# Retiming of the batch pipeline: pointwise PSUM banks, high-half copies, block evictions and the waits before the first attention update

A Trainium2 kernel in raw Bass, reviewed for correctness before it was run.

## The reference

~~~python
import numpy as np
import jax
import jax.numpy as jnp
def _softmax(x, axis=-1):
    return jax.nn.softmax(x, axis=axis)
def _gelu(x):
    return jax.nn.gelu(x, approximate=True)
def _silu(x):
    return jax.nn.silu(x)
def _sigmoid(x):
    return jax.nn.sigmoid(x)
def _layernorm(x, axis=-1, eps=1e-5):
    m = jnp.mean(x, axis=axis, keepdims=True)
    v = jnp.var(x, axis=axis, keepdims=True)
    return (x - m) / jnp.sqrt(v + eps)
def _scatter_add(tgt, idx, src, axis=0):
    return tgt.at[idx].add(src)
def _segment_sum(src, seg, n):
    return jax.ops.segment_sum(src, seg, n)
kernel_name = 'mk_conv_preact_d2_conv_nchw512_f8c2ad'
def setup_inputs(seed: int = 0):
    np.random.seed(seed)
    _w = jnp.asarray
    def _rec_inputs():
        import jax
        import jax.numpy as jnp
        _gk = jax.random.key(seed)
        x = -0.000125 + 0.9999 * jax.random.normal(jax.random.fold_in(_gk, 1), (16, 512, 64, 64), jnp.float32)
        return x
    x = _rec_inputs()
    def _L0_conv_setup():
        import jax, jax.numpy as jnp
        import numpy as np
        NUM_STAGES = 3
        EPS = 1e-06
        def _l2norm(x, axis):
            return x / (EPS + jnp.linalg.norm(x, axis=axis, keepdims=True))
        def _l1norm(x, axis):
            return x / (EPS + jnp.sum(x, axis=axis, keepdims=True))
        key = jax.random.key(seed)
        k1, k2 = jax.random.split(key)
        B, C, H, W, K = (16, 512, 64, 64, 64)
        feats = jax.random.normal(k1, (B, C, H, W), dtype=jnp.float32)
        bases = jax.random.normal(k2, (1, C, K), dtype=jnp.float32) * np.sqrt(2.0 / K)
        return {'feats': feats, 'bases': bases}
    _L0_conv_all = _L0_conv_setup()
    _L0_conv_in = {k: v for k, v in _L0_conv_all.items() if k in ('bases', )}
    del _L0_conv_all
    def _L1_conv_setup():
        import jax, jax.numpy as jnp
        import numpy as np
        from jax import lax
        EPS = 1e-05
        DW_THRESH = 4.0
        PW_THRESH = 0.001
        C_IN = 512
        C_OUT = 512
        def _bn(x, g, b, m, v):
            inv = g * lax.rsqrt(v + EPS)
            return x * inv[None, :, None, None] + (b - m * inv)[None, :, None, None]
        def _prune(x, thresh):
            amax = jnp.max(jnp.abs(x), axis=(2, 3), keepdims=True)
            return jnp.where(amax < thresh, jnp.zeros_like(x), x)
        key = jax.random.key(seed)
        ks = jax.random.split(key, 8)
        B, H, W = (64, 28, 28)
        x = jax.random.normal(ks[0], (B, C_IN, H, W), dtype=jnp.float32)
        dw_w = jax.random.normal(ks[1], (C_IN, 1, 3, 3), dtype=jnp.float32) * 0.1
        dw_b = jax.random.normal(ks[2], (C_IN,), dtype=jnp.float32) * 0.1
        bn1_g = jnp.ones((C_IN,), jnp.float32)
        bn1_b = jnp.zeros((C_IN,), jnp.float32)
        bn1_m = jnp.zeros((C_IN,), jnp.float32)
        bn1_v = jnp.ones((C_IN,), jnp.float32)
        pw_w = jax.random.normal(ks[3], (C_OUT, C_IN, 1, 1), dtype=jnp.float32) * 0.05
        pw_b = jax.random.normal(ks[4], (C_OUT,), dtype=jnp.float32) * 0.1
        bn2_g = jnp.ones((C_OUT,), jnp.float32)
        bn2_b = jnp.zeros((C_OUT,), jnp.float32)
        bn2_m = jnp.zeros((C_OUT,), jnp.float32)
        bn2_v = jnp.ones((C_OUT,), jnp.float32)
        return dict(x=x, dw_w=dw_w, dw_b=dw_b, bn1_g=bn1_g, bn1_b=bn1_b, bn1_m=bn1_m, bn1_v=bn1_v, pw_w=pw_w, pw_b=pw_b, bn2_g=bn2_g, bn2_b=bn2_b, bn2_m=bn2_m, bn2_v=bn2_v)
    _L1_conv_all = _L1_conv_setup()
    _L1_conv_in = {k: v for k, v in _L1_conv_all.items() if k in ('dw_w', 'dw_b', 'bn1_g', 'bn1_b', 'bn1_m', 'bn1_v', 'pw_w', 'pw_b', 'bn2_g', 'bn2_b', 'bn2_m', 'bn2_v', )}
    del _L1_conv_all
    return {
        "x": x,
        "L0_conv_bases": _L0_conv_in["bases"],
        "L1_conv_dw_w": _L1_conv_in["dw_w"],
        "L1_conv_dw_b": _L1_conv_in["dw_b"],
        "L1_conv_bn1_g": _L1_conv_in["bn1_g"],
        "L1_conv_bn1_b": _L1_conv_in["bn1_b"],
        "L1_conv_bn1_m": _L1_conv_in["bn1_m"],
        "L1_conv_bn1_v": _L1_conv_in["bn1_v"],
        "L1_conv_pw_w": _L1_conv_in["pw_w"],
        "L1_conv_pw_b": _L1_conv_in["pw_b"],
        "L1_conv_bn2_g": _L1_conv_in["bn2_g"],
        "L1_conv_bn2_b": _L1_conv_in["bn2_b"],
        "L1_conv_bn2_m": _L1_conv_in["bn2_m"],
        "L1_conv_bn2_v": _L1_conv_in["bn2_v"],
    }
def reference(x, L0_conv_bases, L1_conv_dw_w, L1_conv_dw_b, L1_conv_bn1_g, L1_conv_bn1_b, L1_conv_bn1_m, L1_conv_bn1_v, L1_conv_pw_w, L1_conv_pw_b, L1_conv_bn2_g, L1_conv_bn2_b, L1_conv_bn2_m, L1_conv_bn2_v):
    import jax
    import jax.numpy as jnp
    def _L0_conv_ref(feats, bases):
        import jax, jax.numpy as jnp
        import numpy as np
        NUM_STAGES = 3
        EPS = 1e-06
        def _l2norm(x, axis):
            return x / (EPS + jnp.linalg.norm(x, axis=axis, keepdims=True))
        def _l1norm(x, axis):
            return x / (EPS + jnp.sum(x, axis=axis, keepdims=True))
        B, C, H, W = feats.shape
        f = feats.reshape(B, C, H * W)
        b = _l2norm(bases, axis=1)
        b = jnp.broadcast_to(b, (B, C, b.shape[2]))
        attention = None
        for _ in range(NUM_STAGES):
            attention = jnp.einsum('bcn,bck->bnk', f, b)
            attention = jax.nn.softmax(attention, axis=2)
            attention_normed = _l1norm(attention, axis=1)
            b = jnp.einsum('bcn,bnk->bck', f, attention_normed)
            b = _l2norm(b, axis=1)
        b = jax.lax.stop_gradient(b)
        attention = jax.lax.stop_gradient(attention)
        feats_recon = jnp.einsum('bck,bnk->bcn', b, attention)
        return feats_recon.reshape(B, C, H, W)
    def _L1_conv_ref(x, dw_w, dw_b, bn1_g, bn1_b, bn1_m, bn1_v, pw_w, pw_b, bn2_g, bn2_b, bn2_m, bn2_v):
        import jax, jax.numpy as jnp
        import numpy as np
        from jax import lax
        EPS = 1e-05
        DW_THRESH = 4.0
        PW_THRESH = 0.001
        C_IN = 512
        C_OUT = 512
        def _bn(x, g, b, m, v):
            inv = g * lax.rsqrt(v + EPS)
            return x * inv[None, :, None, None] + (b - m * inv)[None, :, None, None]
        def _prune(x, thresh):
            amax = jnp.max(jnp.abs(x), axis=(2, 3), keepdims=True)
            return jnp.where(amax < thresh, jnp.zeros_like(x), x)
        dn = ('NCHW', 'OIHW', 'NCHW')
        h = lax.conv_general_dilated(x, dw_w, window_strides=(1, 1), padding=((1, 1), (1, 1)), feature_group_count=C_IN, dimension_numbers=dn)
        h = h + dw_b[None, :, None, None]
        h = jax.nn.relu(_bn(h, bn1_g, bn1_b, bn1_m, bn1_v))
        h = _prune(h, DW_THRESH)
        h = lax.conv_general_dilated(h, pw_w, window_strides=(1, 1), padding=((0, 0), (0, 0)), dimension_numbers=dn)
        h = h + pw_b[None, :, None, None]
        h = jax.nn.relu(_bn(h, bn2_g, bn2_b, bn2_m, bn2_v))
        h = _prune(h, PW_THRESH)
        return h
    def _gn(v, G=32, eps=1e-5):
        B_, C_, H_, W_ = v.shape
        g = v.reshape(B_, G, C_ // G, H_, W_)
        m = jnp.mean(g, axis=(2, 3, 4), keepdims=True)
        s = jnp.var(g, axis=(2, 3, 4), keepdims=True)
        return ((g - m) / jnp.sqrt(s + eps)).reshape(v.shape)
    def _ln_c(v, eps=1e-6):
        m = jnp.mean(v, axis=1, keepdims=True)
        s = jnp.var(v, axis=1, keepdims=True)
        return (v - m) / jnp.sqrt(s + eps)
    def _ln_t(v, eps=1e-5):
        m = jnp.mean(v, axis=-1, keepdims=True)
        s = jnp.var(v, axis=-1, keepdims=True)
        return (v - m) / jnp.sqrt(s + eps)
    def _to_tokens(v):
        B_, C_, H_, W_ = v.shape
        return v.reshape(B_, C_, H_ * W_).transpose(0, 2, 1)
    def _from_tokens(t, like):
        B_, C_, H_, W_ = like.shape
        return t.transpose(0, 2, 1).reshape(B_, C_, H_, W_)
    x = x + _L0_conv_ref(_gn(x), L0_conv_bases)
    x = x + _L1_conv_ref(_gn(x), L1_conv_dw_w, L1_conv_dw_b, L1_conv_bn1_g, L1_conv_bn1_b, L1_conv_bn1_m, L1_conv_bn1_v, L1_conv_pw_w, L1_conv_pw_b, L1_conv_bn2_g, L1_conv_bn2_b, L1_conv_bn2_m, L1_conv_bn2_v)
    return x
_drawn_inputs = setup_inputs
def setup_inputs(seed=0):
    import zlib
    import numpy as np
    out = dict(_drawn_inputs(seed))
    spreads = {'L1_conv_bn1_g': (1.0, 0.2),
     'L1_conv_bn1_b': (0.0, 0.1),
     'L1_conv_bn1_m': (0.0, 0.1),
     'L1_conv_bn1_v': (1.0, 0.2),
     'L1_conv_bn2_g': (1.0, 0.6),
     'L1_conv_bn2_b': (0.0, 0.1),
     'L1_conv_bn2_m': (0.0, 0.1),
     'L1_conv_bn2_v': (1.0, 0.6)}
    factors = {'L0_conv_bases': 4.246}
    for name, (base, spread) in spreads.items():
        noise = np.random.default_rng([zlib.crc32(name.encode()), seed]).standard_normal(out[name].shape)
        drawn = base * np.exp(spread * noise) if base else spread * noise
        out[name] = jnp.asarray(drawn.astype(out[name].dtype))
    for name, factor in factors.items():
        out[name] = (out[name] * factor).astype(out[name].dtype)
    return out
~~~

## The kernel before

This version passed the check below.

Parts that the change does not touch are left out, as marked.

~~~python
from contextlib import ExitStack
import numpy as np
import concourse.bass as bass
from concourse import mybir
F32 = mybir.dt.float32
F16 = mybir.dt.float16
ALU = mybir.AluOpType
ACT = mybir.ActivationFunctionType
AX = mybir.AxisListType
P = 128
GROUP = 16
STAGES = 3
EPS_NORM = 1e-6
EPS_GN = 1e-5
EPS_BN = 1e-5
DW_THRESH = 4.0
PW_THRESH = 0.001
BASE_SCALE = 2.0 ** 10
ATTN_SCALE = 2.0 ** 14
PW_SCALE = 2.0 ** 6
PE_TAPS = 4
ROWS = 16
MM = 512
# ... lines 24 to 27 left out
):
    B, C, HH, WW = x.shape
    K = bases.shape[2]
    N = HH * WW
    T = C // P
    NT = N // P
    GRP = MM // K
    NG = NT // GRP
    NC = N // MM
    NR = HH // ROWS
    CH = ROWS * WW
    LOP = N // 4
    PW = WW + 2
    DVE_TAPS = 9 - PE_TAPS
    INV_N = 1.0 / N
    BLOCKS = [(i % 2, i // 2) for i in range(NT // 2)] + [(t, i) for t in (2, 3) for i in range(NT // 4)]
    EARLY = NT // 2
    EV_OWNER = ['v' if e in (0, 1, 3, 5, 8, 9, 12, 13, 15, 16, 18, 20, 23, 25, 27, 29, 31) else 'a' for e in range(NT)]
    AHEAD = NC - 1
    EV_DVE = EV_OWNER.count('v')
    EV_NTH = [EV_OWNER[:e + 1].count(EV_OWNER[e]) for e in range(NT)]
    assert C == 512 and K == 64 and CH == 2 * MM and T == 4
    xv = x.rearrange("b (t p) h w -> b t p (h w)", p=P)
    ov = out.rearrange("b (t p) h w -> b t p (h w)", p=P)
    w_dram = nc.dram_tensor("pw_split", [P, T * 2 * C], F16, kind="Internal").ap()
    with ExitStack() as ctx:
        def sb(name, shape, dt):
            return ctx.enter_context(nc.sbuf_tensor(name, shape, dt))
        step_of = {}
        def sem(name, per, unit=1):
            s = ctx.enter_context(nc.semaphore(name))
# ... lines 59 to 64 left out
        feat16 = feat[:].rearrange("p t n -> p (t n)").bitcast(F16).rearrange("p (t s n) -> p t s n", t=T, s=2)
        pix = sb("pix", [P, NT * 2 * C], F16)
        featT = pix[:].rearrange("p (i s c) -> p i s c", s=2, c=C)
        hid = pix[:].rearrange("p (j t s m) -> p j t s m", t=T, s=2, m=MM)
        stage = sb("stage", [P, N], F32)
        pad = sb("pad", [P, (HH + 2) * PW], F32)
# ... lines 71 to 74 left out
        aT = att16[:, N:2 * N].rearrange("p (i n) -> p i n", n=P)
        pix32 = pix[:].bitcast(F32).rearrange("p (j t m) -> p j t m", t=T, m=MM)
        stage16 = stage[:].bitcast(F16).rearrange("p (s n) -> p s n", s=2)
        halves = [feat16[:, t] for t in range(T - 1)] + [stage16]
        x_st = [stage[:], pad[:, 0:N], stage[:], pad[:, 0:N]]
        res = att
        w16 = sb("w16", [P, T, 2, C], F16)
        diag = sb("diag", [P, 2, PE_TAPS, P], F32)
        upd = diag[:].rearrange("p a b c -> p (a b c)")[:, 0:C]
        base = diag[:].rearrange("p a b c -> p (a b c)")[:, C:2 * C]
        work = sb("work", [P, 4, MM], F32)
        logit = [work[:, i, :].rearrange("p (i k) -> p i k", k=K) for i in range(2)]
        attn = [work[:, 2 + i, :].rearrange("p (i k) -> p i k", k=K) for i in range(2)]
# ... lines 88 to 100 left out
        bn_s = sb("bn_s", [P, NC, 6], F32)
        mv, dev, gm, var_a, s_a, nb_a = col(2, 2), col(4), col(5, 2), col(7), col(8), col(9)
        mx, sm, ri = col(12, GRP), col(20, GRP), col(28, GRP)
        n2, rt, den = col(37), col(38), col(39)
        sums, sm1, nmg, sq, var_c, s_c, nb_c = (
            [col(o + i * w, w) for i in range(T)]
            for o, w in ((80, NC), (140, 1), (144, 1), (148, 1), (152, 1), (156, 1), (160, 1)))
        hov = [col(40 + i * NR, NR) for i in range(2)]
        rov = [col(124 + i * NC, NC) for i in range(2)]
        hm1 = col(58)
        mask1 = col(60, T)
        rm1, mask2 = col(68), col(69)
        prm = sb("prm", [P, 10, T], F32)
        DWB, G1, B1, M1, V1, PWB, G2, B2, M2, V2 = range(10)
        taps = sb("taps", [P, T, 9], F32)
        c1 = sb("c1", [P, T], F32)
        i2 = sb("i2", [P, T], F32)
        c2 = sb("c2", [P, T], F32)
        banks = ctx.enter_context(nc.psum_tensor("banks", [P, 8, MM], F32))
        lg_ps = [banks[:, g, :].rearrange("p (i k) -> p i k", k=K) for g in range(4)]
        dw_ps = [banks[:, 2 * i:2 * i + 2, :].rearrange("p a (h w) -> p (a h) w", w=WW) for i in range(3)]
        mm_ps = [banks[:, i, :] for i in range(6)]
        up_ps = banks[:, 6, :]
        rc_ps = banks[:, 6, :]
        up_t = banks[:, 6, 0:T * K].rearrange("p (t k) -> p t k", k=K)
        tr_ps = [banks[:, 4 + i, :].bitcast(F16) for i in range(3)]
        pw_ps = [banks[:, i, :] for i in (2, 3, 0, 1)]
        sum_ps = banks[:, 7, 0:1]
        st_ps = banks[:, 7, 0:2]
        sd_ps = banks[:, 7, 2:3]
        prm_in = sem("prm_in", 1, 16)
        w_in = sem("w_in", 1, 16)
        bas_in = sem("bas_in", 1, 16)
        const_ok = sem("const_ok", 1)
        setup_p = sem("setup_p", 1)
        setup_v = sem("setup_v", 1)
        setup_a = sem("setup_a", 1)
        setup_t = sem("setup_t", 1)
        w_saved = sem("w_saved", 1, 16)
        gate = ctx.enter_context(nc.semaphore("gate"))
        x_in = [sem(f"x_in{t}", 1, 16) for t in range(T)]
        a_stat = sem("a_stat", T)
        a_gm = sem("a_gm", T)
        a_dev = sem("a_dev", T)
        a_gv = sem("a_gv", T)
        a_var = sem("a_var", T)
        a_pow = sem("a_pow", T)
        a_nb = sem("a_nb", T)
        a_norm = sem("a_norm", T)
        a_hi = sem("a_hi", 2 * T)
        a_lov = sem("a_lov", T)
        a_lop = sem("a_lop", T)
        bns_ok = sem("bns_ok", T)
        gmc_ok = sem("gmc_ok", T)
        dif_ok = sem("dif_ok", T)
        trx_ok = sem("trx_ok", NT)
        evv_ok = sem("evv_ok", EV_DVE)
        eva_ok = sem("eva_ok", NT - EV_DVE)
        lg_ok = sem("lg_ok", STAGES * NG)
        sub_ok = sem("sub_ok", STAGES * NG)
# ... lines 161 to 199 left out
        hov_ok = sem("hov_ok", T * NR)
        h32_ok = sem("h32_ok", T * NR)
        hhi_ok = sem("hhi_ok", T * NR)
        hlo_ok = sem("hlo_ok", T * NR)
# ... lines 204 to 213 left out
        SETUP_V = 13 + 4 * T
# ... lines 215 to 219 left out
        def _(sp):
# ... lines 221 to 226 left out
            def body(b, last):
                for t in range(T):
# ... lines 229 to 236 left out
                    if t == 0:
                        sp.dma_start(w16[:].rearrange("p t s c -> p (t s c)"), w_dram).then_inc(wl_in, 16)
                if not last:
                    sp.wait_ge(x1_ok, nth(x1_ok, b, T * NC))
# ... lines 241 to 243 left out
                for u in range(T):
# ... lines 245 to 247 left out
                    if not last and u < 2:
                        load_x(b + 1, u + 2)
            for i, a in enumerate((dw_b, bn1_g, bn1_b, bn1_m, bn1_v, pw_b, bn2_g, bn2_b, bn2_m, bn2_v)):
                sp.dma_start(prm_rows[i * T:(i + 1) * T, :], a.rearrange("(t p) -> t p", p=P)).then_inc(prm_in, 16)
            sp.dma_start(taps[:], dw_w.rearrange("(t p) o h w -> p t (o h w)", p=P)).then_inc(prm_in, 16)
# ... lines 253 to 256 left out
            sp.wait_ge(setup_v, SETUP_V)
            sp.dma_start(w_dram, w16[:].rearrange("p t s c -> p (t s c)")).then_inc(w_saved, 16)
            sp.wait_ge(setup_t, 2 + T)
            for t in range(T):
# ... lines 261 to 267 left out
        def _(pool):
# ... lines 269 to 275 left out
            def body(b, last):
# ... lines 277 to 292 left out
                for t in range(T):
                    for j in range(NR):
# ... lines 295 to 297 left out
                        pool.wait_ge(hhi_ok, nth(hhi_ok, b, n + 1))
                        pool.tensor_tensor(hid[:, 2 * j:2 * j + 2, t, 1, :], h32[n % 2],
                                                     hid[:, 2 * j:2 * j + 2, t, 0, :], ALU.subtract).then_inc(hlo_ok, 1)
                if not last:
                    pow_a(b + 1, 0)
# ... lines 303 to 347 left out
        def _(act):
            def hi_a(batch, t, h, b_free):
                act.wait_ge(a_norm, nth(a_norm, batch, t + 1))
                if b_free is not None and t < T - 1:
# ... lines 352 to 357 left out
            def squares(b, t):
                act.wait_ge(c_nmg, nth(c_nmg, b, t + 1))
                act.activation(pix32[:, :, t, :], feat[:, t, :].rearrange("p (j m) -> p j m", m=MM),
                               ACT.Square, bias=nmg[t], accum_out=sq[t]).then_inc(c_sq, 1)
            def image(b, t, j):
# ... lines 363 to 371 left out
            def diagonals(b, t):
                if t > 1:
                    act.wait_ge(dwp_ok, nth(dwp_ok, b, (t - 1) * NR))
                for k in range(PE_TAPS):
                    ins = act.activation(diag[:, t % 2, k, :], ident[:], ACT.Identity, scale=taps[:, t, k:k + 1])
                ins.then_inc(diag_ok, 1)
            def hidden(b, t, j):
                n = t * NR + j
                if t + 1 < T and j > 0:
                    image(b, t + 1, j - 1)
                act.wait_ge(tap_ok, nth(tap_ok, b, (n + 1) * DVE_TAPS))
                if n >= 2:
                    act.wait_ge(hlo_ok, nth(hlo_ok, b, n - 1))
                hv = h32[n % 2].rearrange("p a (h w) -> p (a h) w", w=WW)
                act.activation(hv, dw_ps[n % 3], ACT.Relu, bias=c1[:, t:t + 1]).then_inc(h32_ok, 1)
                if t + 1 < T and j == NR - 1:
                    image(b, t + 1, j)
                act.wait_ge(h32_ok, nth(h32_ok, b, n + 1))
                if t >= 2 and j == 0:
                    act.wait_ge(hmax_ok, nth(hmax_ok, b, t - 1))
                act.activation(hid[:, 2 * j:2 * j + 2, t, 1, :], h32[n % 2], ACT.Relu, bias=dwt_c,
                               accum_out=hov[t % 2][:, j:j + 1]).then_inc(hov_ok, 1)
                act.activation(hid[:, 2 * j:2 * j + 2, t, 0, :], h32[n % 2], ACT.Identity).then_inc(hhi_ok, 1)
            def result(b, u, j):
                n = u * NC + j
                act.wait_ge(pw_ok, nth(pw_ok, b, n + 1))
                if u > 0 and j % (NC // 2) == 0:
                    act.wait_ge(y_ok, nth(y_ok, b, 2 * u - 1 + j // (NC // 2)))
                act.activation(res[:, j * MM:(j + 1) * MM], pw_ps[n % 4], ACT.Relu,
                                       bias=c2[:, u:u + 1], scale=i2[:, u:u + 1]).then_inc(r_ok, 1)
            def over(b, u, j):
                n = u * NC + j
                act.wait_ge(r_ok, nth(r_ok, b, n + 1))
                if n >= 4:
                    act.wait_ge(rov_ok, nth(rov_ok, b, n - 3))
                else:
                    act.wait_ge(hlo_ok, nth(hlo_ok, b, T * NR - 1 + n // 2))
                if u >= 2 and j == 0:
                    act.wait_ge(rmax_ok, nth(rmax_ok, b, u - 1))
                act.activation(work[:, n % 4, :], res[:, j * MM:(j + 1) * MM], ACT.Relu, bias=pwt_c,
                               accum_out=rov[u % 2][:, j:j + 1]).then_inc(rov_ok, 1)
            def take_block(b, e):
                act.wait_ge(trx_ok, nth(trx_ok, b, e + 1))
                act.activation(place_T(e),
                               tr_ps[e % 3].rearrange("p (i s c) -> p i s c", s=2, c=P),
                               ACT.Identity).then_inc(eva_ok, 1)
            def body(b, last):
                def exponentials(s, g):
                    n = s * NG + g
                    act.wait_ge(sub_ok, nth(sub_ok, b, n + 1))
                    act.activation(logit[g % 2], logit[g % 2], ACT.Exp, scale=1.0 / BASE_SCALE).then_inc(exp_ok, 1)
                def high(s, g):
                    n = s * NG + g
                    act.wait_ge(att_ok, nth(att_ok, b, n + 1))
                    if g == 0 and s > 0:
                        act.wait_ge(up_ok, nth(up_ok, b, s))
                    act.activation(a_hl[:, g * GRP:(g + 1) * GRP, 0, :], attn[g % 2],
                                   ACT.Identity).then_inc(ahi_ok, 1)
                take_block(b, 17)
                take_block(b, 19)
                exponentials(0, 0)
                take_block(b, 21)
                take_block(b, 22)
                high(0, 0)
                take_block(b, 24)
                take_block(b, 26)
                exponentials(0, 1)
                take_block(b, 28)
                high(0, 1)
                take_block(b, 30)
                exponentials(0, 2)
                for s in range(STAGES):
# ... lines 444 to 462 left out
                        act.wait_ge(base_ok, nth(base_ok, b, s + 1))
                        act.activation(bT[:, 0, :], base, ACT.Identity).then_inc(bhi_ok, 1)
                squares(b, 0)
                act.wait_ge(blo_ok, nth(blo_ok, b, STAGES))
                diagonals(b, 0)
                for j in range(NR):
                    image(b, 0, j)
                squares(b, 1)
                for t in range(T):
                    for j in range(NR):
                        hidden(b, t, j)
                        if j == 0 and t + 1 < T:
                            diagonals(b, t + 1)
                        if j == 2 and t + 2 < T:
                            squares(b, t + 2)
                for u in range(T):
                    for j in range(NC):
                        if not last and u == T - 1:
                            for e in (2 * j - 4, 2 * j - 3):
                                if e >= 0 and EV_OWNER[e] == 'a':
                                    take_block(b + 1, e)
                        result(b, u, j)
                        if j > 0:
                            over(b, u, j - 1)
                        if j == NC - 1:
                            over(b, u, j)
                        for k, at in enumerate(((1, 4), (1, 5), (2, 4), (2, 5), (3, 3), (3, 4), (3, 5), (3, 6))):
                            if not last and (u, j) == at:
                                hi_a(b + 1, k // 2, k % 2, b)
                if not last:
                    for e in range(EARLY - 4, EARLY):
                        if EV_OWNER[e] == 'a':
                            take_block(b + 1, e)
            for t in range(T):
                for h in range(1):
                    act.wait_ge(setup_t, 3 + t)
                    act.activation(w16[:, t, 0, :], banks[:, t, :], ACT.Identity).then_inc(setup_a, 1)
            for t in range(T):
                hi_a(0, t, 0, None)
                hi_a(0, t, 1, None)
            for e in range(EARLY):
                if EV_OWNER[e] == 'a':
                    take_block(0, e)
            with act.Fori(0, B - 1) as b:
                body(b, False)
            body(B - 1, True)
        @block.vector
        def _(dve):
            def stats_a(batch, t):
                dve.wait_ge(x_in[t], nth(x_in[t], batch, 1))
                for j in range(NC):
                    ins = dve.bn_stats(bn_s[:, j, :], x_st[t][:, j * MM:(j + 1) * MM])
                ins.then_inc(bns_ok, 1)
                dve.wait_ge(bns_ok, nth(bns_ok, batch, t + 1))
                dve.sem_inc(gate, 1)
                dve.bn_aggr(mv, bn_s[:].rearrange("p j s -> p (j s)")).then_inc(a_stat, 1)
            def spread_a(batch, t):
                dve.wait_ge(a_gm, nth(a_gm, batch, t + 1))
                dve.tensor_copy(gm, st_ps).then_inc(gmc_ok, 1)
                dve.wait_ge(gmc_ok, nth(gmc_ok, batch, t + 1))
# ... lines 523 to 532 left out
            def low_a(batch, t):
                dve.wait_ge(a_hi, nth(a_hi, batch, 2 * t + 2))
                dve.tensor_tensor(halves[t][:, 1, LOP:N], x_st[t][:, LOP:N],
                                  halves[t][:, 0, LOP:N], ALU.subtract).then_inc(a_lov, 1)
            def take_block(b, e):
                dve.wait_ge(trx_ok, nth(trx_ok, b, e + 1))
                dve.tensor_copy(place_T(e),
                                tr_ps[e % 3].rearrange("p (i s c) -> p i s c", s=2, c=P)).then_inc(evv_ok, 1)
            def softmax(b, n, g):
                dve.wait_ge(lg_ok, nth(lg_ok, b, n + 1))
# ... lines 543 to 581 left out
            def add_x(b, t, j):
# ... lines 583 to 585 left out
                dve.scalar_tensor_tensor(
                    feat[:, t, j * MM:(j + 1) * MM], mm_ps[(t * NC + j) % 6] if t < 2 else rc_ps,
                    1.0 / (BASE_SCALE * ATTN_SCALE), stage[:, j * MM:(j + 1) * MM], ALU.mult, ALU.add,
                    accum_out=sums[t][:, j:j + 1]).then_inc(x1_ok, 1)
            def sum_c(b, t):
# ... lines 591 to 601 left out
            def depthwise(b, n):
                t, j = n // NR, n % NR
                dve.wait_ge(dwp_ok, nth(dwp_ok, b, n + 1))
                for i, k in enumerate(range(PE_TAPS, 9)):
                    dy, dx = k // 3, k % 3
                    if i > 0:
# ... lines 608 to 622 left out
            def prune(b, t):
                dve.wait_ge(hov_ok, nth(hov_ok, b, (t + 1) * NR))
                dve.tensor_reduce(hm1, hov[t % 2], AX.X, ALU.add).then_inc(hmax_ok, 1)
                dve.wait_ge(hmax_ok, nth(hmax_ok, b, t + 1))
                dve.tensor_scalar(mask1[:, t:t + 1], hm1, 0.0, None, ALU.is_gt).then_inc(mask1_ok, 1)
                dve.wait_ge(mask1_ok, nth(mask1_ok, b, t + 1))
                if t == 0:
                    dve.wait_ge(wl_in, nth(wl_in, b, 1))
                dve.tensor_scalar(w16[:, t], w16[:, t], mask1[:, t:t + 1], None, ALU.mult).then_inc(w_ok, 1)
            def finish(b, u):
                dve.wait_ge(rov_ok, nth(rov_ok, b, (u + 1) * NC))
                dve.tensor_reduce(rm1, rov[u % 2], AX.X, ALU.add).then_inc(rmax_ok, 1)
                dve.wait_ge(rmax_ok, nth(rmax_ok, b, u + 1))
                dve.tensor_scalar(mask2, rm1, 0.0, None, ALU.is_gt).then_inc(mask2_ok, 1)
                dve.wait_ge(mask2_ok, nth(mask2_ok, b, u + 1))
                for h in range(2):
                    px = slice(h * N // 2, (h + 1) * N // 2)
                    dve.scalar_tensor_tensor(feat[:, u, px], res[:, px], mask2, feat[:, u, px],
                                             ALU.mult, ALU.add).then_inc(y_ok, 1)
            def body(b, last):
                softmax(b, 0, 0)
                normalise(b, 0, 0)
                take_block(b, 23)
                total(b, 0, 0)
                take_block(b, 25)
                softmax(b, 1, 1)
                take_block(b, 27)
                normalise(b, 1, 1)
                take_block(b, 29)
                total(b, 1, 1)
                softmax(b, 2, 2)
                take_block(b, 31)
                for s in range(STAGES):
                    for g in range(3 if s == 0 else 0, NG + 1):
                        if g < NG:
                            softmax(b, s * NG + g, g)
                        if g >= 1:
                            normalise(b, s * NG + g - 1, g - 1)
                            total(b, s * NG + g - 1, g - 1)
                    if s == STAGES - 1:
                        for g in range(2):
                            dve.wait_ge(tra_ok, nth(tra_ok, b, g + 1))
                            dve.tensor_copy(aT[:, g * GRP:(g + 1) * GRP, :],
                                            tr_ps[g % 2].rearrange("p (i n) -> p i n", n=P)).then_inc(aTv_ok, 1)
                    rebase(b, s)
                for j in range(NC):
                    add_x(b, 0, j)
                sum_c(b, 0)
                mean_c(b, 0)
                for j in range(NC):
                    if j == 6:
                        var_c_(b, 0)
                    add_x(b, 1, j)
                    if j == 6:
                        bias_c(b, 0)
                sum_c(b, 1)
                mean_c(b, 1)
                for j in range(NC // 2):
# ... lines 681 to 686 left out
                if last:
                    for u in range(T):
                        finish(b, u)
                else:
                    nb = b + 1
                    stats_a(nb, 0)
                    spread_a(nb, 0)
                    scale_a(nb, 0)
                    stats_a(nb, 1)
                    finish(b, 0)
                    spread_a(nb, 1)
                    scale_a(nb, 1)
                    low_a(nb, 0)
                    finish(b, 1)
                    stats_a(nb, 2)
                    spread_a(nb, 2)
                    low_a(nb, 1)
                    scale_a(nb, 2)
                    finish(b, 2)
                    take_block(nb, 0)
                    take_block(nb, 1)
                    take_block(nb, 3)
                    stats_a(nb, 3)
                    take_block(nb, 5)
                    spread_a(nb, 3)
                    scale_a(nb, 3)
                    take_block(nb, 8)
                    take_block(nb, 9)
                    low_a(nb, 2)
                    take_block(nb, 12)
                    take_block(nb, 13)
                    take_block(nb, 15)
                    low_a(nb, 3)
                    finish(b, 3)
                    for e in (16, 18, 20):
                        take_block(nb, e)
            n = [0]
            def step(ins):
                n[0] += 1
                ins.then_inc(setup_v, 1)
                dve.wait_ge(setup_v, n[0])
            dve.wait_ge(setup_t, 1)
            step(dve.tensor_copy(prm[:], banks[:, 7, 0:10 * T].rearrange("p (i t) -> p i t", t=T)))
            step(dve.tensor_scalar(prm[:, V1, :], prm[:, V1, :], EPS_BN, None, ALU.add))
            step(dve.tensor_scalar(prm[:, V2, :], prm[:, V2, :], EPS_BN, None, ALU.add))
            dve.wait_ge(setup_p, 3)
            step(dve.tensor_tensor(prm[:, G1, :], prm[:, G1, :], prm[:, V1, :], ALU.mult))
            step(dve.tensor_tensor(prm[:, G2, :], prm[:, G2, :], prm[:, V2, :], ALU.mult))
            step(dve.tensor_tensor(prm[:, DWB:DWB + 1, :], prm[:, DWB:DWB + 1, :], prm[:, M1:M1 + 1, :], ALU.subtract))
            step(dve.tensor_tensor(prm[:, PWB, :], prm[:, PWB, :], prm[:, M2, :], ALU.subtract))
            step(dve.tensor_tensor(prm[:, DWB, :], prm[:, DWB, :], prm[:, G1, :], ALU.mult))
            step(dve.tensor_tensor(prm[:, PWB, :], prm[:, PWB, :], prm[:, G2, :], ALU.mult))
            dve.wait_ge(bas_in, 16)
            step(dve.tensor_tensor(work[:, 2, 0:T * K], work[:, 0, 0:T * K], work[:, 0, 0:T * K], ALU.mult))
            dve.wait_ge(setup_t, 2)
            step(dve.tensor_copy(work[:, 1, 0:K], up_ps[:, 0:K]))
            dve.wait_ge(setup_p, 4)
            step(dve.tensor_scalar(work[:, 1, 0:K], work[:, 1, 0:K], EPS_NORM, None, ALU.add))
            step(dve.reciprocal(work[:, 1, 0:K], work[:, 1, 0:K]))
            for t in range(T):
# ... lines 747 to 750 left out
                dve.wait_ge(setup_a, t + 1)
                step(dve.tensor_tensor(w16[:, t, 1, :], banks[:, t, :], w16[:, t, 0, :], ALU.subtract))
                step(dve.tensor_scalar(taps[:, t, :], taps[:, t, :], prm[:, G1, t:t + 1], None, ALU.mult))
            assert n[0] == SETUP_V, n[0]
# ... lines 755 to 762 left out
            for e in range(EARLY + 5):
                if EV_OWNER[e] == 'v':
                    take_block(0, e)
            with dve.Fori(0, B - 1) as b:
                body(b, False)
            body(B - 1, True)
        @block.tensor
        def _(pe):
            mm = nc.tensor.matmul
            def stat_a(batch, t):
                pe.wait_ge(a_stat, nth(a_stat, batch, t + 1))
                mm(st_ps, gavg[:], mv, start=True, stop=True).then_inc(a_gm, 1)
            def spread_a(batch, t):
                pe.wait_ge(a_dev, nth(a_dev, batch, t + 1))
                mm(sd_ps, gavg[:], dev, start=True, stop=True).then_inc(a_gv, 1)
            def logits(bh, g, tiles):
                for i in range(GRP):
                    nt = g * GRP + i
                    px = slice(nt * P, (nt + 1) * P)
                    for t in tiles:
                        for fs, bs in ((0, 0), (0, 1), (1, 0)):
                            ins = mm(lg_ps[g][:, i, :], halves[t][:, fs, px], bh[:, t, bs, :],
                                     start=(i == 0 and t == 0 and fs + bs == 0),
                                     stop=(t == T - 1 and fs == 1), skip_group_check=True)
                return ins
            def turn_block(b, e):
                if e >= 3:
                    own, ev = (evv_ok, EV_NTH[e - 3]) if EV_OWNER[e - 3] == 'v' else (eva_ok, EV_NTH[e - 3])
                    pe.wait_ge(own, nth(own, b, ev))
                pe.sem_inc(gate, 1)
                t, blk = BLOCKS[e]
                out_v = tr_ps[e % 3].rearrange("p (i s c) -> p i s c", s=2, c=P)
                for i in range(4):
                    for fs in range(2):
                        px = slice((4 * blk + i) * P, (4 * blk + i + 1) * P)
                        ins = nc.tensor.transpose(out_v[:, i, fs, :], halves[t][:, fs, px], ident16[:])
                ins.then_inc(trx_ok, 1)
            def turn_attn(b, g):
                pe.wait_ge(alo_ok, nth(alo_ok, b, (STAGES - 1) * NG + g + 1))
# ... lines 802 to 804 left out
                for i in range(GRP):
                    ins = nc.tensor.transpose(tr_ps[g % 2][:, i * P:(i + 1) * P],
                                              a_hl[:, g * GRP + i].rearrange("p s k -> p (s k)"), ident16[:])
                ins.then_inc(tra_ok, 1)
            def update(b, s, g):
                for i in range(GRP):
                    nt = g * GRP + i
                    first, end = nt == 0, nt == NT - 1
                    mm(up_ps, a_hl[:, nt].rearrange("p s k -> p (s k)"), featT[:, nt, 0, :],
                       start=first, stop=False, skip_group_check=True)
                    ins = mm(up_ps[0:K], a_hl[:, nt, 0, :], featT[:, nt, 1, :],
                             start=False, stop=end, skip_group_check=True)
                return ins
            def recon(b, c):
                t, j = c // NC, c % NC
# ... lines 820 to 822 left out
                elif c >= 6:
                    pe.wait_ge(x1_ok, nth(x1_ok, b, c - 5))
                mm(o, bT[:, 0, t * P:(t + 1) * P], aT[:, 4 * j:4 * j + 4, :], start=True, stop=False)
                mm(o, bT[0:K, 1, t * P:(t + 1) * P], aT[0:K, 4 * j:4 * j + 4, :],
                   start=False, stop=True).then_inc(rec_ok, 1)
            def depthwise(b, n):
                t, j = n // NR, n % NR
                if j == 0:
                    pe.wait_ge(diag_ok, nth(diag_ok, b, t + 1))
                if n < 2:
                    pe.wait_ge(x1_ok, nth(x1_ok, b, 2 * NC - 2 + 2 * n))
                if n >= 3:
                    pe.wait_ge(h32_ok, nth(h32_ok, b, n - 2))
                for h in range(2):
                    c = 2 * NC + NC // 2 + 2 * (n - 1) + h
                    if n > 0 and c < T * NC:
                        recon(b, c)
                    pe.wait_ge(img_ok, nth(img_ok, b, t * NR + min(j + 1 + h, NR)))
                    o = banks[:, 2 * (n % 3) + h, :].rearrange("p (h w) -> p h w", w=WW)
                    for k in range(PE_TAPS):
                        r = j * ROWS + h * ROWS // 2 + k // 3
                        ins = mm(o, diag[:, t % 2, k, :], img[:, r:r + ROWS // 2, k % 3:k % 3 + WW],
                                 start=(k == 0), stop=(k == PE_TAPS - 1))
                        if n == 0 and k % 2 == 0:
                            recon(b, 2 * NC + 2 * h + k // 2)
                ins.then_inc(dwp_ok, 1)
            def pointwise(b, u, j, tiles):
                n = u * NC + j
                for t in tiles:
                    if t == 0 and n >= 4:
                        pe.wait_ge(r_ok, nth(r_ok, b, n - 3))
                    elif t == 0:
                        pe.wait_ge(h32_ok, nth(h32_ok, b, T * NR - 2 + n // 2 * 2))
                    if t == T - 1 and u == 0:
                        pe.wait_ge(hlo_ok, nth(hlo_ok, b, t * NR + j // 2 + 1))
                    if n == 0:
                        pe.wait_ge(w_ok, nth(w_ok, b, t + 1))
                    for ws, hs in ((0, 0), (0, 1), (1, 0)):
                        ins = mm(pw_ps[n % 4], w16[:, t, ws, u * P:(u + 1) * P], hid[:, j, t, hs, :],
                                 start=(t == 0 and ws + hs == 0), stop=(t == T - 1 and ws == 1))
                if tiles[-1] == T - 1:
                    ins.then_inc(pw_ok, 1)
            def body(b, last):
                for s in range(STAGES):
                    if s == 0:
                        for g in range(NG):
                            logits(b0_hl, g, [0])
                        for g in range(NG):
                            logits(b0_hl, g, [1])
                        pe.wait_ge(a_lov, nth(a_lov, b, T - 1))
                        pe.wait_ge(a_lop, nth(a_lop, b, T - 1))
                        for g in range(NG):
                            logits(b0_hl, g, [2])
                        for e in range(EARLY, EARLY + 5):
                            turn_block(b, e)
                        pe.wait_ge(a_lov, nth(a_lov, b, T))
                        pe.wait_ge(a_lop, nth(a_lop, b, T))
                        for g in range(NG):
                            logits(b0_hl, g, [T - 1]).then_inc(lg_ok, 1)
                        for e in range(EARLY + 5, NT):
                            turn_block(b, e)
                        pe.wait_ge(evv_ok, nth(evv_ok, b, EV_DVE))
                        pe.wait_ge(eva_ok, nth(eva_ok, b, NT - EV_DVE))
                    else:
                        pe.wait_ge(blo_ok, nth(blo_ok, b, s))
                        for g in range(NG):
                            logits(b_hl, g, range(T)).then_inc(lg_ok, 1)
                    for g in range(NG):
                        pe.wait_ge(alo_ok, nth(alo_ok, b, s * NG + g + 1))
                        ins = update(b, s, g)
                    ins.then_inc(up_ok, 1)
                    if s == STAGES - 1:
                        turn_attn(b, 0)
                        turn_attn(b, 1)
                    pe.wait_ge(asum_ok, nth(asum_ok, b, (s + 1) * NG))
                    for half in range(2):
                        for g in range(NG):
                            ins = mm(sum_ps[half * K:(half + 1) * K], asum[:, g, :], one_c,
                                     start=(g == 0), stop=(g == NG - 1))
                    ins.then_inc(ssum_ok, 1)
                    pe.wait_ge(upc_ok, nth(upc_ok, b, s + 1))
                    mm(up_ps, fold[:], upd, start=True, stop=True).then_inc(fold_ok, 1)
                    if s == STAGES - 1:
                        for g in range(2, NG):
                            turn_attn(b, g)
                    if s < STAGES - 1:
                        pe.wait_ge(base_ok, nth(base_ok, b, s + 1))
                        pe.wait_ge(n2_ok, nth(n2_ok, b, s + 1))
                        pe.sem_inc(gate, 1)
                        for t in range(T):
                            ins = nc.tensor.transpose(up_t[:, t, :], base[0:K, t * P:(t + 1) * P], ident[0:K, 0:K])
                        ins.then_inc(bt_ok, 1)
                pe.wait_ge(blo_ok, nth(blo_ok, b, STAGES))
                pe.wait_ge(aTv_ok, nth(aTv_ok, b, 2))
                pe.wait_ge(aTa_ok, nth(aTa_ok, b, 2))
                def mean_c(t):
                    pe.wait_ge(c_sum, nth(c_sum, b, t + 1))
                    if t > 0:
                        pe.wait_ge(c_var, nth(c_var, b, t))
                    mm(st_ps[:, 0:1], gavg[:], sm1[t], start=True, stop=True).then_inc(c_gm, 1)
                def var_c_(t):
                    pe.wait_ge(c_sq, nth(c_sq, b, t + 1))
                    mm(sd_ps, gavg[:], sq[t], start=True, stop=True).then_inc(c_gv, 1)
                for c in range(NC):
                    recon(b, c)
# ... lines 928 to 941 left out
                for u in range(T):
                    for j in range(NC):
                        pointwise(b, u, j, [T - 1] if u * NC + j < 4 else range(T))
                        if last:
                            continue
                        for t, at in enumerate(((0, 2), (0, 7), (2, 5), (3, 4))):
                            if (u, j) == at:
                                stat_a(b + 1, t)
                        for t, at in enumerate(((0, 3), (1, 2), (2, 6), (3, 5))):
                            if (u, j) == at:
                                spread_a(b + 1, t)
                        if u == T - 1:
# ... lines 954 to 961 left out
            pe.wait_ge(prm_in, 16 * 11)
            nc.tensor.transpose(banks[:, 7, 0:10 * T], prm_rows, ident[0:10 * T, 0:10 * T]).then_inc(setup_t, 1)
            pe.wait_ge(setup_v, 10)
            for t in range(T):
                ins = mm(up_ps[:, 0:K], onesf, work[:, 2, t * K:(t + 1) * K], start=(t == 0), stop=(t == T - 1))
            ins.then_inc(setup_t, 1)
            pe.wait_ge(w_in, 16)
            for t in range(T):
                for u in range(T):
                    ins = mm(banks[:, t, u * P:(u + 1) * P], stage[:, u * C + t * P:u * C + (t + 1) * P], scaled,
                             start=True, stop=True)
                ins.then_inc(setup_t, 1)
            for t in range(T):
                stat_a(0, t)
# ... lines 976 to 981 left out
_INS = ['x', 'L0_conv_bases', 'L1_conv_dw_w', 'L1_conv_dw_b', 'L1_conv_bn1_g', 'L1_conv_bn1_b', 'L1_conv_bn1_m',
        'L1_conv_bn1_v', 'L1_conv_pw_w', 'L1_conv_pw_b', 'L1_conv_bn2_g', 'L1_conv_bn2_b', 'L1_conv_bn2_m',
        'L1_conv_bn2_v']
def kernel(**inputs):
# ... lines 986 to 991 left out
    for name in _INS:
        a = _np.ascontiguousarray(inputs[name])
        arrays[f"in_{name}_dram"] = a
        args.append(nc.dram_tensor(f"in_{name}_dram", a.shape, _mybir.dt.from_np(a.dtype), kind="ExternalInput").ap())
    shape = inputs['x'].shape
    args.append(nc.dram_tensor("out_0_dram", shape, _mybir.dt.float32, kind="ExternalOutput").ap())
# ... lines 998 to 1001 left out
~~~

## The change

The change removes stalls at three seams of the per-batch pipeline. The first four pointwise outputs go to banks 2 to 5, so they need not wait for the last depthwise strip in banks 0 and 1. The last high/low split of the next batch moves behind the current batch's results, and `finish(b, 3)` and the eviction of block 31 move earlier. The first-stage attention update waits group by group for the transposed pixels it reads, instead of for all 32 blocks.

~~~diff
--- before.py
+++ after.py
@@ -123,9 +123,9 @@
         up_ps = banks[:, 6, :]
         rc_ps = banks[:, 6, :]
         up_t = banks[:, 6, 0:T * K].rearrange("p (t k) -> p t k", k=K)
         tr_ps = [banks[:, 4 + i, :].bitcast(F16) for i in range(3)]
-        pw_ps = [banks[:, i, :] for i in (2, 3, 0, 1)]
+        pw_ps = [banks[:, i, :] for i in (2, 3, 4, 5)] + [banks[:, (2, 3, 0, 1)[n % 4], :] for n in range(4, T * NC)]
         sum_ps = banks[:, 7, 0:1]
         st_ps = banks[:, 7, 0:2]
         sd_ps = banks[:, 7, 2:3]
         prm_in = sem("prm_in", 1, 16)
@@ -396,9 +396,9 @@
                 n = u * NC + j
                 act.wait_ge(pw_ok, nth(pw_ok, b, n + 1))
                 if u > 0 and j % (NC // 2) == 0:
                     act.wait_ge(y_ok, nth(y_ok, b, 2 * u - 1 + j // (NC // 2)))
-                act.activation(res[:, j * MM:(j + 1) * MM], pw_ps[n % 4], ACT.Relu,
+                act.activation(res[:, j * MM:(j + 1) * MM], pw_ps[n], ACT.Relu,
                                        bias=c2[:, u:u + 1], scale=i2[:, u:u + 1]).then_inc(r_ok, 1)
             def over(b, u, j):
                 n = u * NC + j
                 act.wait_ge(r_ok, nth(r_ok, b, n + 1))
@@ -485,15 +485,17 @@
                         if j > 0:
                             over(b, u, j - 1)
                         if j == NC - 1:
                             over(b, u, j)
-                        for k, at in enumerate(((1, 4), (1, 5), (2, 4), (2, 5), (3, 3), (3, 4), (3, 5), (3, 6))):
+                        for k, at in enumerate(((1, 4), (1, 5), (2, 4), (2, 5), (3, 4), (3, 5))):
                             if not last and (u, j) == at:
                                 hi_a(b + 1, k // 2, k % 2, b)
                 if not last:
                     for e in range(EARLY - 4, EARLY):
                         if EV_OWNER[e] == 'a':
                             take_block(b + 1, e)
+                    for h in range(2):
+                        hi_a(b + 1, T - 1, h, b)
             for t in range(T):
                 for h in range(1):
                     act.wait_ge(setup_t, 3 + t)
                     act.activation(w16[:, t, 0, :], banks[:, t, :], ACT.Identity).then_inc(setup_a, 1)
@@ -648,11 +650,11 @@
                 softmax(b, 1, 1)
                 take_block(b, 27)
                 normalise(b, 1, 1)
                 take_block(b, 29)
+                take_block(b, 31)
                 total(b, 1, 1)
                 softmax(b, 2, 2)
-                take_block(b, 31)
                 for s in range(STAGES):
                     for g in range(3 if s == 0 else 0, NG + 1):
                         if g < NG:
                             softmax(b, s * NG + g, g)
@@ -715,10 +717,10 @@
                     low_a(nb, 2)
                     take_block(nb, 12)
                     take_block(nb, 13)
                     take_block(nb, 15)
+                    finish(b, 3)
                     low_a(nb, 3)
-                    finish(b, 3)
                     for e in (16, 18, 20):
                         take_block(nb, e)
             n = [0]
             def step(ins):
@@ -851,15 +853,15 @@
                 for t in tiles:
                     if t == 0 and n >= 4:
                         pe.wait_ge(r_ok, nth(r_ok, b, n - 3))
                     elif t == 0:
-                        pe.wait_ge(h32_ok, nth(h32_ok, b, T * NR - 2 + n // 2 * 2))
+                        pe.wait_ge(h32_ok, nth(h32_ok, b, T * NR - 2 + n // 2))
                     if t == T - 1 and u == 0:
                         pe.wait_ge(hlo_ok, nth(hlo_ok, b, t * NR + j // 2 + 1))
                     if n == 0:
                         pe.wait_ge(w_ok, nth(w_ok, b, t + 1))
                     for ws, hs in ((0, 0), (0, 1), (1, 0)):
-                        ins = mm(pw_ps[n % 4], w16[:, t, ws, u * P:(u + 1) * P], hid[:, j, t, hs, :],
+                        ins = mm(pw_ps[n], w16[:, t, ws, u * P:(u + 1) * P], hid[:, j, t, hs, :],
                                  start=(t == 0 and ws + hs == 0), stop=(t == T - 1 and ws == 1))
                 if tiles[-1] == T - 1:
                     ins.then_inc(pw_ok, 1)
             def body(b, last):
@@ -880,16 +882,18 @@
                         for g in range(NG):
                             logits(b0_hl, g, [T - 1]).then_inc(lg_ok, 1)
                         for e in range(EARLY + 5, NT):
                             turn_block(b, e)
-                        pe.wait_ge(evv_ok, nth(evv_ok, b, EV_DVE))
-                        pe.wait_ge(eva_ok, nth(eva_ok, b, NT - EV_DVE))
                     else:
                         pe.wait_ge(blo_ok, nth(blo_ok, b, s))
                         for g in range(NG):
                             logits(b_hl, g, range(T)).then_inc(lg_ok, 1)
                     for g in range(NG):
                         pe.wait_ge(alo_ok, nth(alo_ok, b, s * NG + g + 1))
+                        if s == 0:
+                            done = NT - NC + 2 * g + 2
+                            pe.wait_ge(evv_ok, nth(evv_ok, b, EV_OWNER[:done].count('v')))
+                            pe.wait_ge(eva_ok, nth(eva_ok, b, EV_OWNER[:done].count('a')))
                         ins = update(b, s, g)
                     ins.then_inc(up_ok, 1)
                     if s == STAGES - 1:
                         turn_attn(b, 0)
~~~

## The check

The check is the build for the chip, then a run in the instruction-level simulator with its race detector on. The run must end, and the outputs must be finite and agree with the reference within bounds. The ways it can end:

A. it passes
B. a data race: two accesses to the same memory (SBUF, PSUM or DRAM) that nothing orders, a PSUM bank conflict among them
C. a semaphore race: a wait that different increments can meet, or an increment or clear that is not ordered with a wait and can change what the wait sees
D. deadlock or hang: instructions wait on each other for ever, whether the build finds the cycle, the simulator stops, or the run times out
E. NaN or inf turns up in an output or on the way
F. wrong values: finite, but they differ from the reference by more than the check allows
G. a read of memory that was never written or still holds another tile's data, or an access out of bounds
H. the build refuses the kernel: no space, an operand or instruction that the hardware rules do not allow, or a check of the builder such as low-precision accumulation
I. the chip stops the program with an error

## The review, before the run

Constants: T=4, NT=32, NG=4, NC=8, NR=4, EARLY=16. There are 17 vector-owned and 15 scalar-owned blocks.

**Pointwise banks: safe.**
- Depthwise 13, 14 and 15 use banks 2-3, 4-5 and 0-1. Outputs n=0,1 wait `h32_ok` 14 and n=2,3 wait 15, so their banks have been read.
- Outputs n=6,7 enter banks 0-1 after `r_ok` 3 and 4. Every `result` follows ACT's own wait for `h32_ok` 16 in `hidden`, so depthwise 15 has been read.
- n=4 and n=5 wait for results 0 and 1. From n=8 on, the bank's previous user is n-4, which `r_ok >= n-3` covers.
- `pw_ps` has 4+28 = 32 entries for n up to 31.
- Next-batch transposes reuse banks 4 and 5 only in u=3, long after PE has waited past `r_ok` 4.

**Moved `hi_a` and `finish`: safe.**
- `a_hi` still rises 8 per batch in the same order of t.
- `finish(b, 3)` needs `rov_ok` 32, all issued before ACT reaches block 14 and `hi_a(b + 1, 3, …)`. `low_a(nb, 3)` then needs `a_hi` 8, and ACT does not wait for `finish(b, 3)` on the way. No cycle appears.
- `finish(b, 3)` still precedes the next batch's attention writes into `att`.

**Block 31 earlier: no deadlock.** Turn 31 needs block 28, which ACT takes after `exponentials(0, 1)`. That needs only `softmax(b, 1, 1)`, which DVE has already issued.

**Group waits before `update`: data.** Group g reads pixel tiles 8g to 8g+7, so its last blocks are 24+2g and 25+2g. `done = 26 + 2g` therefore covers every `featT` operand. The counts match: `EV_OWNER[:26]` holds 14 'v' and 12 'a', and [:32] holds 17 and 15.

**Group waits before `update`: the accumulator bank.** This place deserves the least trust. `up_ps = banks[:, 6, :]`, and `tr_ps = [banks[:, 4 + i, :]…]` makes `tr_ps[2]` bank 6 as well. Block 29 has 29 % 3 = 2, so it is transposed into bank 6 and read out by DVE in `take_block(b, 29)`.

The removed pair `evv_ok … EV_DVE` and `eva_ok … NT - EV_DVE` made PE wait for that read. What PE knows at `update(b, 0, 0)` is now:
- `evv_ok` 14 from the new wait: blocks through 25.
- Turn 30 waited on block 27, so `evv_ok` is 15.
- Turn 31 waited on block 28, so `eva_ok` is 14.
- `alo_ok` 1: the low half of attention group 0, which follows `normalise(b, 0, 0)` and `high(0, 0)`. The elided producer of that half has no visible reason to wait for a later eviction.

Block 29 is the 16th vector eviction, and none of these waits implies it. The 16th is first demanded at g=2 (`done = 30`), after two groups have accumulated in bank 6.

DVE's order is `take_block(b, 27)`, `normalise(b, 1, 1)`, `take_block(b, 29)`. While DVE normalises, PE can finish turns 30 and 31 and issue the `start=True` matmul into bank 6. That matmul can overwrite block 29 before or during its copy. The Trainium skill's PSUM page says a TensorE write and a VectorE read of the same bank and quadrant at once are a collision, and these accesses hit the same bytes.

Blocks 30 and 31 lie in banks 4 and 5, so they do not conflict with `up_ps`. Bank 6 alone needs either a wait for `evv_ok` 16 before g=0 or a different accumulator bank.

This hazard occurs in the first batch, ahead of the moved end-of-batch code. A damaged block 29 would also give wrong channels in t=3, but with the detector on, the unordered pair should be reported first.

Shapes, dtypes and arithmetic are unchanged. No new uninitialised read or out-of-range index was found.

Chances: A 6%, B 87%, C 1%, D 2%, E 0.5%, F 2%, G 1%, H 0.3%, I 0.2%.

Forecast: B.

## The result

The version produced NaN or inf.

~~~text
NonfiniteError: banks has 2014 nan elements, 1.53656005859375%
~~~

## The repair

A later version passed the same check. Against the failing version:

~~~diff
--- before.py
+++ after.py
@@ -884,19 +884,19 @@
                         for e in range(EARLY + 5, NT):
                             turn_block(b, e)
                     else:
                         pe.wait_ge(blo_ok, nth(blo_ok, b, s))
                         for g in range(NG):
                             logits(b_hl, g, range(T)).then_inc(lg_ok, 1)
                     for g in range(NG):
                         pe.wait_ge(alo_ok, nth(alo_ok, b, s * NG + g + 1))
                         if s == 0:
-                            done = NT - NC + 2 * g + 2
+                            done = max(NT - NC + 2 * g + 2, NT - 2)
                             pe.wait_ge(evv_ok, nth(evv_ok, b, EV_OWNER[:done].count('v')))
                             pe.wait_ge(eva_ok, nth(eva_ok, b, EV_OWNER[:done].count('a')))
                         ins = update(b, s, g)
                     ins.then_inc(up_ok, 1)
                     if s == STAGES - 1:
                         turn_attn(b, 0)
                         turn_attn(b, 1)
                     pe.wait_ge(asum_ok, nth(asum_ok, b, (s + 1) * NG))
                     for half in range(2):
~~~

## Why

**The fault.** PSUM bank 6 has two uses at this seam. It is the accumulator, `up_ps = banks[:, 6, :]`. It is also the third transpose target, because `tr_ps = [banks[:, 4 + i, :].bitcast(F16) for i in range(3)]` makes `tr_ps[2]` bank 6.

Block 29 has 29 % 3 = 2, so it is transposed into bank 6. `EV_OWNER` gives it to the vector engine, as the 16th vector eviction. In the version before, PE waited for all 17 vector evictions (`evv_ok … EV_DVE`) before any `update`. The change removed that wait and put a pair in each group, counted up to the last block the group reads.

For g=0, `done = NT - NC + 2 * g + 2` is 26. `EV_OWNER[:26]` holds 14 'v', so PE waits for evictions through block 25. PE has also waited for block 27 (15th, in turn 30) and for block 28 (scalar, in turn 31). Nothing visible makes it wait for block 29.

**The order of events.** In DVE's code `take_block(b, 29)` stands behind `normalise(b, 1, 1)`. Meanwhile ACT can take block 28 after `exponentials(0, 1)`. PE can then finish turns 30 and 31 and issue the first `mm(up_ps, …, start=first)`. Its stationary operand has 128 columns and its moving operand 512, so it overwrites all of bank 6 with fp32 sums. DVE then reads the bank through the fp16 view.

**The arithmetic of the message.** 2014 is 1.53656005859375% of 131072, which is 128 × 1024: one bank seen as fp16. The low half of a full-mantissa fp32 word is nearly a random 16-bit pattern. Of the 65536 patterns, 2046 are fp16 NaN. The bank has 65536 low halves, so about 2046 NaN are expected, with a spread of about 45. The high halves give none unless the sum is enormous. The count of 2014 fits a wholly overwritten bank; half a bank would give about 1023.

A `dw_ps` view also has 131072 elements, in fp32. The size alone therefore does not name the reader; the fraction and the repair point to the copy of block 29.

**The repair.** `done = max(NT - NC + 2 * g + 2, NT - 2)` gives 30 for g = 0, 1 and 2, and 32 for g = 3. `EV_OWNER[:30]` holds 16 'v', so the first `update` now waits for block 29's copy to complete before bank 6 is overwritten. This is a cure: it orders the write after the read. The scalar count becomes 14, which turn 31 had already enforced. Blocks 30 and 31 lie in banks 4 and 5, so they need no earlier wait.

The repair leaves everything else in place: the `pw_ps` banks, the looser `h32_ok` wait, the moved `hi_a` and `finish(b, 3)`, and the earlier `take_block(b, 31)`. None of them caused this failure.

**Not settled.** The message names neither the instruction nor the batch. It also does not show whether the race detector would have reported the same pair had the values been finite.

## On a chip

Yes, if the timing falls the same way: by the code shown nothing orders the copy of block 29 before the overwrite, and if the matmul ends first the copy puts fp32 bit patterns, NaN among them, into `featT`. If the two overlap, the Trainium skill's PSUM page says a TensorE write and a VectorE read of one bank and quadrant raise `PSUM_COLLISION` and colliding reads return wrong data. No chip run is shown.

## The review in hindsight

The review found the cause: block 29 in bank 6, the 14 evictions awaited at g=0, and the 16th that nothing orders. It chose B where the result was E, and gave E 0.5%.

The step that went wrong is "A damaged block 29 would also give wrong channels in t=3, but with the detector on, the unordered pair should be reported first." Two things were assumed there: that the damage would be finite, and that the race report comes before any check on values. No line supports the second.

The first could have been tested in the code. The bank is written as fp32 by `mm(up_ps, …)` and read through `.bitcast(F16)`. In an fp16 view of full-mantissa fp32 sums, about one element in 64 is NaN, so an overwritten bank was almost certain to hold some. The review checked that the accesses "hit the same bytes" but did not ask what those bytes mean to the reader. That question could have moved much of the 87% to E.

## What to carry to other kernels

When a blanket wait is split into per-group waits, list everything the old wait protected. Besides the operands each group reads, that includes the bank the group writes, whose earlier reader may be a later block than any operand requires.

When an unordered overwrite is found, compare the dtype of the writer with that of the reader. Full-mantissa fp32 sums read through an fp16 view give NaN in about one element of 64, so a value check can stop the run where a race report was expected.
